# A change to a kernel

A Trainium2 kernel in raw Bass. Each change is traced through the code before it is run; then its result is given, and at the end why.

## The inputs

From the reference program:

~~~python
kernel_name = 'mk_gnn_ffn_d4_gnn_r16_923d71'
~~~

The reference program's inputs, by name, type and shape:

~~~text
x: float32 [625, 512]
src: int32 [10000]
dst: int32 [10000]
edge_attr_128: float32 [10000, 128]
node_vec1: float32 [625, 1]
L0_gnn_eps: float32 []
L0_gnn_W1: float32 [512, 1024]
L0_gnn_b1: float32 [1024]
L0_gnn_g1: float32 [1024]
L0_gnn_be1: float32 [1024]
L0_gnn_W2: float32 [1024, 512]
L0_gnn_b2: float32 [512]
L0_gnn_g2: float32 [512]
L0_gnn_be2: float32 [512]
L0_ffn_router_w: float32 [512, 8]
L0_ffn_w1: float32 [8, 512, 128]
L0_ffn_b1: float32 [8, 128]
L0_ffn_w2: float32 [8, 128, 512]
L0_ffn_b2: float32 [8, 512]
L0_ffn_gamma: float32 [8, 512]
L0_ffn_beta: float32 [8, 512]
L1_gnn_We: float32 [3, 128, 512]
L1_gnn_be: float32 [3, 512]
L1_gnn_eps: float32 [3]
L1_gnn_W1: float32 [3, 512, 512]
L1_gnn_b1: float32 [3, 512]
L1_gnn_W2: float32 [3, 512, 512]
L1_gnn_b2: float32 [3, 512]
L1_gnn_gamma: float32 [3, 512]
L1_gnn_beta: float32 [3, 512]
L1_gnn_Wf: float32 [512, 512]
L1_gnn_bf: float32 [512]
L1_ffn_w_gating: float32 [512, 6]
L1_ffn_gamma: float32 [512]
L1_ffn_w1: float32 [6, 512, 128]
L1_ffn_w2: float32 [6, 128, 512]
L2_gnn_f_w1: float32 [64, 16]
L2_gnn_f_b1: float32 [16]
L2_gnn_f_w2: float32 [16, 16]
L2_gnn_f_b2: float32 [16]
L2_gnn_s1_w: float32 [4, 16, 512]
L2_gnn_s1_b: float32 [4, 512]
L2_gnn_b1_w: float32 [4, 16, 512]
L2_gnn_b1_b: float32 [4, 512]
L2_gnn_wq: float32 [4, 512, 512]
L2_gnn_bq: float32 [4, 512]
L2_gnn_wk: float32 [4, 512, 512]
L2_gnn_bk: float32 [4, 512]
L2_gnn_wv: float32 [4, 512, 512]
L2_gnn_bv: float32 [4, 512]
L2_gnn_wo: float32 [4, 512, 512]
L2_gnn_bo: float32 [4, 512]
L2_gnn_s2_w: float32 [4, 16, 512]
L2_gnn_s2_b: float32 [4, 512]
L2_gnn_b2_w: float32 [4, 16, 512]
L2_gnn_b2_b: float32 [4, 512]
L2_gnn_m_w1: float32 [4, 512, 512]
L2_gnn_m_b1: float32 [4, 512]
L2_gnn_m_w2: float32 [4, 512, 512]
L2_gnn_m_b2: float32 [4, 512]
L2_ffn_router_w: float32 [64, 512]
L2_ffn_bias_corr: float32 [64]
L2_ffn_Wg: float32 [64, 512, 160]
L2_ffn_Wu: float32 [64, 512, 160]
L2_ffn_Wd: float32 [64, 160, 512]
L2_ffn_sWg: float32 [512, 512]
L2_ffn_sWu: float32 [512, 512]
L2_ffn_sWd: float32 [512, 512]
L3_gnn_W1: float32 [512, 512]
L3_gnn_b1: float32 [512]
L3_gnn_W2: float32 [512, 512]
L3_gnn_b2: float32 [512]
L3_ffn_gate_w: float32 [512, 8]
L3_ffn_gate_b: float32 [8]
L3_ffn_w1: float32 [8, 512, 1024]
L3_ffn_b1: float32 [8, 1024]
L3_ffn_w2: float32 [8, 1024, 512]
L3_ffn_b2: float32 [8, 512]
~~~

## The kernel

This version passes the check below. Parts that the changes do not touch are left out, as marked.

~~~python
import concourse.bass as bass
from concourse import mybir
from contextlib import ExitStack
F32 = mybir.dt.float32
BF16 = mybir.dt.bfloat16
F16 = mybir.dt.float16
I32 = mybir.dt.int32
U32 = mybir.dt.uint32
ALU = mybir.AluOpType
ACT = mybir.ActivationFunctionType
AX = mybir.AxisListType
N, E, D = 625, 10000, 512
R = 125
T = N // R
PARTS = ((0, 112), (112, R))
EC = E // R
HF = 313
NP = 2 * HF
KD = D // 128
# ... lines 20 to 28 left out
    def mark(self, ins):
        ins.then_inc(self.sem, 1)
        self.n += 1
    def wait(self):
        self.engine.wait_ge(self.sem, self.n)
    def link(self, ins):
        self.mark(ins)
        self.wait()
class Ring:
    def __init__(self, readers, sems, slots):
        self.readers, self.sems, self.slots = readers, sems, slots
# ... lines 40 to 53 left out
        last = nc.tensor.matmul(out, lhs(k), rhs(k), start=(k == 0), stop=(k == nk - 1))
# ... lines 55 to 67 left out
    def sems(self, *names):
        return [self.ctx.enter_context(self.nc.semaphore(n)) for n in names]
# ... lines 70 to 110 left out
    for _, by_name in retired:
# ... lines 112 to 114 left out
    for ctx, _ in retired:
# ... lines 116 to 133 left out
def edges_block(nc, p, b, A):
# ... lines 135 to 141 left out
    G, NG, NB = 10, EC // 10, T
    KR, RG, RR, LG = 6, 4, 3, 4
    groups = NSLOT // RG
    qt = b.QT[:, :, :].rearrange("p k n -> p (k n)")
    hf = b.H[:, :, :].rearrange("p t d -> p (t d)")
    def chunk(g):
        at = 8192 + 3968 * (g % 2)
# ... lines 149 to 162 left out
    with nc.Block(no_gpsimd_drain=True) as block:
# ... lines 164 to 179 left out
        def _(pool):
# ... lines 181 to 185 left out
            nc.gpsimd.affine_select(out=b.tri[:, :], in_=b.tri[:, :], compare_op=ALU.is_gt, fill=0.0,
                                    base=0, pattern=[[1, 128]], channel_multiplier=-1).then_inc(s["constants"], 1)
# ... lines 188 to 190 left out
            nc.gpsimd.affine_select(out=b.ident[:, :], in_=b.ident[:, :], compare_op=ALU.not_equal, fill=1.0,
                                    base=0, pattern=[[-1, 128]], channel_multiplier=1).then_inc(s["pool_done"], 1)
# ... lines 193 to 206 left out
        def _(pe):
# ... lines 208 to 213 left out
            for g in range(NG):
                place_hot, _, fields = chunk(g)
# ... lines 216 to 252 left out
        def _(dve):
# ... lines 254 to 290 left out
            step = 1
# ... lines 292 to 322 left out
            for g in range(NG):
                place_hot, slot_hot, fields = chunk(g)
# ... lines 325 to 424 left out
def l0_gnn_block(nc, p, b, A):
# ... lines 426 to 429 left out
    W1 = b.W[:, 0:4096].rearrange("p (k n) -> p k n", k=KD)
    W2 = b.W[:, 4096:8192].rearrange("p (k n) -> p k n", k=H1)
    C = b.col_of
    with nc.Block(no_gpsimd_drain=True) as block:
# ... lines 434 to 454 left out
        def _(dve):
# ... lines 456 to 475 left out
            rest, rounded = b.V[0:96, 0, :], b.V[0:96, 1, 0:256].bitcast(BF16)
# ... lines 477 to 591 left out
def l0_ffn_block(nc, p, b, A):
# ... lines 593 to 597 left out
    NE, TD = 8, 3
    GA = 3 * R
    TP = T - TD
    TL = 2
    BETA_BANKS = (0, 1, 2, 3, 0)
    BETA_ORDER = (2, 3, 4, 0, 1)
    W1 = b.W[:, 0:4096].rearrange("p (e k f) -> p e k f", e=NE, k=KD)
    W2 = b.W[:, 4096:8192].rearrange("p (e n) -> p e n", e=NE)
# ... lines 606 to 609 left out
    with nc.Block(no_gpsimd_drain=True) as block:
# ... lines 611 to 710 left out
        def _(pool):
            pool.wait_ge(p.f0_gamma, 32)
            for e in range(NE):
                first = TL if e == NE - 1 else 0
# ... lines 715 to 841 left out
def l1_gnn_block(nc, p, b, A, hb):
# ... lines 843 to 856 left out
    NL, GR, HR, PR, G = 3, 12, 8, 3, 4
# ... lines 858 to 860 left out
    W1 = b.W[:, w0 + 512:w0 + 2560].rearrange("p (k n) -> p k n", k=KD)
    W2 = b.W[:, w0 + 2560:w0 + 4608].rearrange("p (k n) -> p k n", k=KD)
# ... lines 863 to 868 left out
    pf = b.P[:, :, :].rearrange("p t n -> p (t n)")
# ... lines 870 to 873 left out
    NE, NF = 6, 64
# ... lines 875 to 898 left out
    with nc.Block(no_gpsimd_drain=True) as block:
        @block.sync
        def _(sp):
# ... lines 902 to 952 left out
            for n in range(2):
                sp.wait_ge(s["affine_zero"], n + 1)
                for part in range(2):
                    at = 1024 * n + 512 * part
# ... lines 957 to 992 left out
        def _(pe):
# ... lines 994 to 1001 left out
            def first(layer, m, bank, group, half):
# ... lines 1003 to 1065 left out
            def next_condition(t):
# ... lines 1067 to 1072 left out
                for i in range(2):
                    last = nc.tensor.matmul(b.ps[0:R, COND[t][i], :], b.GT[32 * i:32 * i + 32, t * R:(t + 1) * R],
                                            b.affine[0][32 * i:32 * i + 32, i * D:(i + 1) * D], start=True, stop=True,
                                            tile_position=(32 * i, 0))
# ... lines 1077 to 1586 left out
def l2_gnn_block(nc, p, b, A):
# ... lines 1588 to 1593 left out
    NL, NH = 4, 4
    NJ = NH * T
    Wq, Wk, Wv, Wo, M1, M2 = (b.W[:, 2048 * i:2048 * (i + 1)].rearrange("p (k n) -> p k n", k=KD) for i in range(6))
    P = [b.P[0:R, u, :] for u in range(5)]
    ht = b.HT[:, :, :].rearrange("p k n -> p (k n)")
# ... lines 1599 to 1604 left out
    QA, TL = (20, 21, 22, 25), (16, 17)
# ... lines 1606 to 1613 left out
    with nc.Block(no_gpsimd_drain=True) as block:
# ... lines 1615 to 1647 left out
        def _(pool):
            def add_row(layer, n, t):
                pool.wait_ge(s["y_ready"], norm(layer, n, t))
                at, done = (512, s["bo_added"]) if n == 0 else (1024, s["mb2_added"])
# ... lines 1652 to 1663 left out
        def _(pe):
# ... lines 1665 to 1670 left out
            def cond(layer, n, t):
# ... lines 1672 to 1675 left out
                for a in range(2):
                    last = nc.tensor.matmul(b.ps[0:R, 6 + a, :], b.GT[32 * a:32 * a + 32, t * R:(t + 1) * R],
                                            b.affine[n][32 * a:32 * a + 32, a * D:(a + 1) * D], start=True, stop=True,
                                            tile_position=(32 * a, 0))
# ... lines 1680 to 1831 left out
        def _(act):
            def plus_one(layer, n):
                act.wait_ge(p.g2_affine[n], 32 * (layer + 1))
                nc.scalar.activation(b.affine[n][0:32, 0:D], b.affine[n][0:32, 0:D], ACT.Identity,
                                     bias=b.ident[0:32, 16:17]).then_inc(s["plus_one"], 1)
# ... lines 1837 to 1921 left out
        def _(dve):
# ... lines 1923 to 1926 left out
            def last_norm(t):
                c.wait()
# ... lines 1929 to 1934 left out
            def norm_second(layer, n, t):
                c.wait()
# ... lines 1937 to 1946 left out
            def attention_added(layer, t):
                dve.wait_ge(s["o_mm"], T * layer + t + 1)
                dve.wait_ge(s["bo_added"], T * layer + t + 1)
                v.tensor_tensor(b.H[0:R, t, :], b.H[0:R, t, :], b.ps[0:R, 5, :], ALU.add).then_inc(s["h1_added"], 1)
# ... lines 1951 to 1958 left out
            def value_out(layer, t):
# ... lines 1960 to 1962 left out
                v.tensor_tensor(b.V[0:R, t, :], b.ps[0:R, 5 - t % 2, :], b.RB[0:R, 0:D], ALU.add).then_inc(s["v_out"], 1)
# ... lines 1964 to 1973 left out
            for layer in range(NL):
# ... lines 1975 to 1977 left out
                for m in range(NH):
                    dve.wait_ge(s["q_mm"], NH * layer + m + 1)
# ... lines 1980 to 1983 left out
                for i in range(NJ):
                    t = i // NH
                    if i < NH:
                        dve.wait_ge(s["qb_mm"], NH * layer + i + 1)
# ... lines 1988 to 2014 left out
                norm_first(4, b.H)
                norm_second(layer, 1, 4)
                norm_third(layer, 1, 4)
                for t in range(T):
# ... lines 2019 to 2022 left out
                    else:
                        norm_first(t, b.H)
                        norm_second(layer + 1, 0, t)
                        norm_third(layer + 1, 0, t)
# ... lines 2027 to 2039 stand in the diff
    pf, lf = (x[:, :, :].rearrange("p t n -> p (t n)") for x in (b.P, b.LOGC))
    ht, vf = (x[:, :, :].rearrange("p t n -> p (t n)") for x in (b.HT, b.V))
    TE = T * NE
    def table(at, n=TE):
        return pf[0:R, at:at + n]
    def by_tile(x):
        return x.rearrange("p (t e) -> p t e", t=T)
    picks = table(0, K * TE)
    scores, biased, masked = (by_tile(table(1920 + TE * i)) for i in range(3))
    found, found_int = table(2880, T * K), table(2912, T * K).bitcast(I32)
    in_slot_int, slot_int = (table(2944 + 32 * i, T * K).bitcast(I32) for i in range(2))
    in_slot, slot = (table(3008 + 32 * i, T * K) for i in range(2))
    group_pick = table(2880, TG * T * NG).rearrange("p (k t g) -> p k t g", k=TG, t=T)
    hot = b.RB[0:R, 512:512 + TE]
    prod = ht[0:R, 2560:2560 + K * TE]
    up = [vf[:, 384 * i:384 * (i + 1)] for i in range(2)]
    value, value_int = lf[0:R, 512:512 + T * K], lf[0:R, 544:544 + T * K].bitcast(I32)
# ... lines 2057 to 2066 stand in the diff
        @block.sync
        def _(sp):
            clear_retired(sp, retired)
# ... lines 2070 to 2087 stand in the diff
            for x in (*r.in_rows[0:4], vf[:, 375:384], vf[:, 634:2048]):
                nc.gpsimd.memset(x, 0.0).then_inc(s["cleared"], 1)
            for j, (m, lo, hi) in enumerate(units):
                pool.wait_ge(s["read"], 2 * (j + 1))
                nc.gpsimd.tensor_tensor(b.HT[:, m, lo:hi], b.HT[:, m, lo:hi], up[j % 2][:, 0:hi - lo], ALU.mult)\
                    .then_inc(s["hidden"], 1)
            pool.wait_ge(s["hidden"], len(units))
# ... lines 2095 to 2097 left out
            for sl in range(r.GR):
                r.gather(pool, sl)
        @block.tensor
        def _(pe):
            def unit(j):
# ... lines 2103 to 2105 left out
                for i, done in ((0, s["gate_mm"]), (1, s["up_mm"])):
                    matmul_rows(nc, b.ps[:, 2 * (j % 2) + i, 0:hi - lo], lambda k: sW[i][:, k, m * 128:(m + 1) * 128],
                                lambda k: b.XT[:, k, lo:hi], KD).then_inc(done, 1)
# ... lines 2109 to 2131 left out
            pe.wait_ge(s["slots"], 1)
            nc.tensor.matmul(b.ps[0:NE, 4, 2:3], b.tri[0:NE, 0:NE], slots, start=True, stop=True)\
                .then_inc(s["first_mm"], 1)
            unit(5)
            pe.wait_ge(s["first"], 1)
            nc.tensor.matmul(by_tile(b.ps[0:R, 6, 0:TE]), b.ones[0:NE, 0:R],
                             diag.unsqueeze(1).to_broadcast([NE, T, NE]), start=False, stop=True).then_inc(s["placed"], 1)
            pe.wait_ge(s["behind"], 1)
            nc.tensor.matmul(b.ps[:, 4, 128:128 + NH], b.ones[0:NE, :], behind, start=True, stop=True)\
                .then_inc(s["expert_mm"], 1)
            unit(6)
# ... lines 2143 to 2152 stand in the diff
        @block.scalar
        def _(act):
            act.wait_ge(s["logits"], 1)
            nc.scalar.activation(scores, by_tile(b.ps[0:R, 7, 0:TE]), ACT.Sigmoid).then_inc(s["scores"], 1)
            for j, (m, lo, hi) in enumerate(units):
                act.wait_ge(s["gate_mm"], j + 1)
                nc.scalar.activation(b.HT[:, m, lo:hi], b.ps[:, 2 * (j % 2), 0:hi - lo], ACT.Silu).then_inc(s["read"], 1)
                act.wait_ge(s["up_mm"], j + 1)
# ... lines 2161 to 2165 left out
        def _(dve):
# ... lines 2167 to 2169 left out
            group, gh = b.gate_tmp[0:R, :, :], b.gate_hot[0:R, :, :]
            def tops_of(x):
                for t in range(T):
                    c.mark(v.max(tops[0:R, t, :], x[:, t, :]))
                c.wait()
                for t in range(T):
                    c.mark(v.max_index(idx[0:R, t, :], tops[0:R, t, :], x[:, t, :]))
                c.wait()
# ... lines 2178 to 2191 left out
            c.wait()
# ... lines 2193 to 2199 left out
            c.wait()
# ... lines 2201 to 2203 left out
            c.wait()
            tops_of(masked)
            for k in range(K):
                c.mark(v.tensor_tensor(by_tile(picks[:, k * TE:(k + 1) * TE]),
                                       b.iota[0:R, 0:NE].unsqueeze(1).to_broadcast(wide),
                                       idxf[0:R, :, k:k + 1].to_broadcast(wide), ALU.is_equal))
            c.wait()
            v.reduce_sum(hot, picks.rearrange("p (k a) -> p a k", k=K), AX.X).then_inc(s["hot"], 1)
            c.link(v.tensor_tensor(by_place(prod), by_place(picks),
                                   over_places(scores.rearrange("p t e -> p (t e)")), ALU.mult))
            c.link(v.reduce_sum(r.gates, prod.rearrange("p (a e) -> p a e", e=NE), AX.X))
            c.link(v.reduce_sum(b.few[0:R, 0, 0:T], r.gates.rearrange("p (k t) -> p t k", k=K), AX.X))
            c.link(v.tensor_scalar(b.few[0:R, 0, 0:T], b.few[0:R, 0, 0:T], 1e-20, None, ALU.add))
            c.link(v.reciprocal(b.few[0:R, 1, 0:T], b.few[0:R, 0, 0:T]))
# ... lines 2218 to 2254 stand in the diff
            dve.wait_ge(s["table_mm"], T * K)
            c.link(v.tensor_scalar(row_float, b.ps[:, 7, 0:NU], float(NOWHERE), None, ALU.add))
            v.tensor_copy(b.slot_row[:, 0:NU], row_float).then_inc(s["row"], 1)
            dve.wait_ge(s["row"], 1)
            v.tensor_scalar(b.slot_node[:, 0:NU], b.slot_row[:, 0:NU], 1023 + NOWHERE, None, ALU.bitwise_and)\
# ... lines 2260 to 2264 left out
class Route:
    def __init__(self, nc, b, A, ne, k, ns, rows):
        self.nc, self.b, self.A = nc, b, A
        self.ne, self.k, self.ns, self.rows = ne, k, ns, rows
    def expert(self, sp, sl):
        return sp.value_load(self.b.slot_expert[0:1, sl:sl + 1], min_val=0, max_val=self.ne - 1)
    def weights(self, name, e):
        return self.A[name][bass.ds(e, 1), :, :].rearrange("a p n -> p (a n)")
    def gather(self, pool, sl):
        self.nc.gpsimd.indirect_dma_start(
            self.in_rows[sl % self.GR], None, self.b.node_rows,
            bass.IndirectOffsetOnAxis(ap=self.b.slot_node[:, sl:sl + 1], axis=0), bounds_check=N - 1,
            oob_is_err=False).then_inc(self.arrived[sl % self.GR], 16)
    def scatter(self, pool, sl, out, done):
        self.nc.gpsimd.indirect_dma_start(
# ... lines 2280 to 2303 stand in the diff
        super().__init__(nc, b, A, *args)
        self.w_first = [b.W[:, 4096 * u:4096 * (u + 1)] for u in range(2)]
        self.w_second = [b.W[:, 8192 + 4096 * u:8192 + 4096 * (u + 1)] for u in range(2)]
        self.bias = [b.lcols[:, 0:8], b.lcols[:, 8:16]]
        self.in_rows = b.gathered
        self.gates = b.LOGC[:, :, :].rearrange("p t n -> p (t n)")[0:R, 608:608 + T * self.k]
    def load_first(self, sp, sl):
        u = sl % 2
        e = self.expert(sp, sl)
        sp.dma_start(self.w_first[u], self.weights("L3_ffn_w1", e)).then_inc(self.w1_in[u], 16)
        sp.dma_start(self.bias[u], self.weights("L3_ffn_b1", e)).then_inc(self.w1_in[u], 16)
    def load_second(self, sp, sl):
        u = sl % 2
        sp.dma_start(self.w_second[u], self.weights("L3_ffn_w2", self.expert(sp, sl))).then_inc(self.w2_in[u], 16)
# ... lines 2318 to 2324 stand in the diff
                   "d_mm", "y_mm", "copied")
    w_in, arrived, rows = r.w_in, r.arrived, r.in_rows
    scattered = r.scattered = p.sems(*(f"f2_rows_out{u}" for u in range(YR)))
    p.g3_weights, p.g3_rows, p.f3_in = p.sems("g3_weights_in", "g3_rows_in", "f3_in")
    Wgu = [x.rearrange("p (k n) -> p k n", k=KD) for x in r.w_gu]
    ht = b.HT[:, :, :].rearrange("p k n -> p (k n)")
    xT = [ht[:, 512 * i:512 * (i + 1)].rearrange("p (k n) -> p k n", k=KD) for i in range(2)]
    hid = [ht[:, 1024 + HM * i:1024 + HM * (i + 1)] for i in range(4)]
    rest = [ht[:, 1536 + 128 * i:1664 + 128 * i] for i in range(2)]
# ... lines 2334 to 2360 stand in the diff
                pool.wait_ge(s["copied"], u + 1)
                r.scatter(pool, u, b.result[u % YR][:, :], scattered[u % YR])
            for u in range(NU + LAG):
                if u + GR < NU:
                    pool.wait_ge(s["x_mm"], u + 1)
                    r.gather(pool, u + GR)
                if u >= LAG:
                    scatter(u - LAG)
        @block.tensor
        def _(pe):
            def rows_transposed(u):
                pe.wait_ge(arrived[u % GR], 16 * (u // GR + 1))
                if u:
                    pe.wait_ge(s["xt_ready"], u)
                for k in range(KD):
                    last = nc.tensor.transpose(b.ps[:, 0, k * 128:(k + 1) * 128],
                                               rows[u % GR][:, k * 128:(k + 1) * 128], b.ident[:, :])
# ... lines 2378 to 2423 stand in the diff
                if u + 1 < NU:
# ... lines 2425 to 2438 stand in the diff
                act.wait_ge(s["x_mm"], u + 1)
                if u >= 2:
                    act.wait_ge(s["gu_mm"], u - 1)
                nc.scalar.activation(xT[u % 2], b.ps[:, 0, :].rearrange("p (k n) -> p k n", k=KD), ACT.Copy)\
                    .then_inc(s["xt_ready"], 1)
            rows_out(0)
            for u in range(NU):
                if u + 1 < NU:
                    rows_out(u + 1)
                act.wait_ge(s["gu_mm"], u + 1)
                if u >= 2:
                    act.wait_ge(s["h_ready"], 2 * (u - 1))
                nc.scalar.activation(sil[u % 2], b.ps[:, 1 + u % 2, 0:HE], ACT.Silu).then_inc(s["silu"], 1)
# ... lines 2452 to 2481 stand in the diff
                    v.tensor_tensor(hid[u % 4], sil[u % 2][:, 0:HM], b.ps[:, 1 + u % 2, HE:HE + HM], ALU.mult)\
                        .then_inc(s["h_ready"], 1)
                    if g >= 2:
                        dve.wait_ge(s["rest_mm"], g - 1)
                    v.tensor_tensor(rest[g % 2][:, at:at + 32], sil[u % 2][:, HM:HE],
                                    b.ps[:, 1 + u % 2, HE + HM:2 * HE], ALU.mult).then_inc(s["h_ready"], 1)
    close_retired(retired)
def l3_block(nc, p, b, A, r2, r3):
    retired = retire(p)
    NE, K, NS, K2 = r3.ne, r3.k, r3.ns, r2.k
# ... lines 2492 to 2498 left out
    r3.w1_in, r3.w2_in = p.sems("f3_w1_in0", "f3_w1_in1"), p.sems("f3_w2_in0", "f3_w2_in1")
    r3.arrived = p.sems(*(f"f3_rows_in{u}" for u in range(r3.GR)))
    r3.last_gate, r3.last_node = b.smax[:, 0:1], b.smax[:, 1:2]
    p.f3_stored, p.f3_b2 = p.sems("f3_rows_stored", "f3_b2_in")
    W1, W2 = (x[:, :, :].rearrange("p t n -> p (t n)")[:, 0:2048].rearrange("p (k n) -> p k n", k=KD)
# ... lines 2504 to 2507 left out
    lf = b.LOGC[:, :, :].rearrange("p t n -> p (t n)")
# ... lines 2509 to 2513 left out
    slots, slots_int, slots_sh = lf[0:NE, 1152:1153], lf[0:NE, 1154:1155].bitcast(I32), lf[0:NE, 1156:1157].bitcast(I32)
    base, ends = lf[0:NE, 1158:1159], lf[0:NE, 1160:1161]
    diag, behind = lf[0:NE, 1216:1216 + NE], lf[0:NE, 1280:1280 + NS]
    place_hot = [lf[0:R, 1408 + 128 * i:1536 + 128 * i] for i in range(T * K)]
    slot_value = [lf[0:R, 2688 + 18 * i:2688 + 18 * i + NS] for i in range(T * K)]
    row_float = lf[:, 1312:1312 + NS]
# ... lines 2520 to 2523 left out
    found, in_slot, slot = (lf[0:R, 3040 + 12 * i:3040 + 12 * i + T * K] for i in range(3))
    found_int, in_slot_int, slot_int = (lf[0:R, 3076 + 12 * i:3076 + 12 * i + T * K].bitcast(I32) for i in range(3))
    hot = lf[0:R, 1340:1340 + TE]
    logits, gates = b.logits[0:R, :, :], b.gates[0:R, :, :]
    tops, idx, idxf = b.top_val, b.top_idx, b.top_idxf
    B2_BANKS = (2, 3, 4, 6, 7)
    with nc.Block(no_gpsimd_drain=True) as block:
        @block.sync
        def _(sp):
            for u in range(len(r2.scattered)):
                sp.wait_ge(r2.scattered[u], 16 * len(range(u, r2.ns, len(r2.scattered))))
# ... lines 2535 to 2546 left out
            for t in range(T):
                sp.wait_ge(s["yn_ready"], t + 1)
                for lo, hi in PARTS:
                    sp.dma_start(b.node_rows[t * R + lo:t * R + hi, :], b.XN[lo:hi, t, :]).then_inc(p.f3_stored, 16)
            sp.wait_ge(s["summed"], T * K2)
            sp.wait_ge(s["expert"], 1)
# ... lines 2553 to 2555 left out
            sp.wait_ge(p.f3_stored, 32 * (T + K))
            sp.wait_ge(s["row"], 1)
        @block.gpsimd
        def _(pool):
# ... lines 2560 to 2565 left out
            pool.wait_ge(p.g3_rows, 16)
            nc.gpsimd.tensor_tensor(b.RB[:, 0:D], b.RB[:, 0:D], b.RB[:, D:2 * D], ALU.add).then_inc(s["row_summed"], 1)
            pool.wait_ge(s["row_summed"], 1)
            for t in range(T):
                pool.wait_ge(s["xn_ready"], t + 1)
                nc.gpsimd.tensor_tensor(b.X[0:R, t, :], b.X[0:R, t, :], b.RB[0:R, 0:D], ALU.add).then_inc(s["biased"], 1)
            pool.wait_ge(p.f3_stored, 32 * (T + K))
# ... lines 2573 to 2576 left out
        def _(pe):
# ... lines 2578 to 2600 left out
            def scored(t):
                pe.wait_ge(s["yt_ready"], t + 1)
                matmul_rows(nc, b.ps[0:R, 4, t * NE:(t + 1) * NE], lambda k: b.XT[:, k, t * R:(t + 1) * R],
                            lambda k: b.router[:, k * NE:(k + 1) * NE], KD).then_inc(s["logits"], 1)
# ... lines 2605 to 2609 left out
            pe.wait_ge(p.g3_weights, 32)
# ... lines 2611 to 2654 left out
            pe.wait_ge(s["slots"], 1)
            nc.tensor.matmul(b.ps[0:NE, 5, 2:3], b.tri[0:NE, 0:NE], slots, start=True, stop=True).then_inc(s["base_mm"], 1)
            pe.wait_ge(s["base"], 1)
            nc.tensor.matmul(by_tile(b.ps[0:R, 0, 0:TE]), b.ones[0:NE, 0:R],
                             diag.unsqueeze(1).to_broadcast([NE, T, NE]), start=False, stop=True).then_inc(s["placed"], 1)
# ... lines 2660 to 2667 left out
            for j in range(T * K):
                pe.wait_ge(s["place_hot"], 2 * (j + 1) + 1)
# ... lines 2670 to 2767 left out
            v.tensor_copy(slots, slots_sh).then_inc(s["slots"], 1)
# ... lines 2769 to 2774 left out
            v.tensor_scalar(diag, b.ident[0:NE, 0:NE], base, 128.0, ALU.mult, ALU.mult).then_inc(s["base"], 1)
# ... lines 2776 to 2789 left out
            v.tensor_copy(b.slot_expert[:, 0:NS], b.slot_weight[:, 0:NS]).then_inc(s["expert"], 1)
# ... lines 2791 to 2816 left out
def l3_routed_block(nc, p, b, A, r, out):
    NS, U, GR, YR, H2 = r.ns, 2, r.GR, 4, 2 * D // 128
# ... lines 2819 to 2827 left out
    W1 = [x.rearrange("p (k n) -> p k n", k=KD) for x in r.w_first]
    W2 = [x.rearrange("p (k n) -> p k n", k=H2) for x in r.w_second]
    ht = b.HT[:, :, :].rearrange("p k n -> p (k n)")
    xT = [ht[:, 512 * i:512 * (i + 1)].rearrange("p (k n) -> p k n", k=KD) for i in range(2)]
    hT = [ht[:, 1024 * (i + 1):1024 * (i + 2)].rearrange("p (k n) -> p k n", k=H2) for i in range(2)]
    with nc.Block(no_gpsimd_drain=True) as block:
        @block.sync
        def _(sp):
# ... lines 2836 to 2842 left out
            for t in range(T):
                for k in range(r.k):
                    at = 1024 * (k + 1) + t * R
# ... lines 2846 to 2895 left out
        def _(act):
            for sl in range(NS):
                u = sl % U
                act.wait_ge(w1_in[u], 32 * (sl // U + 1))
                for m in range(H2):
                    act.wait_ge(s["hidden_mm"], sl * H2 + m + 1)
                    if m == 0 and sl >= 2:
                        act.wait_ge(s["y_mm"], sl - 1)
# ... lines 2904 to 2906 left out
        def _(dve):
# ... lines 2908 to 2915 left out
            for sl in range(NS):
# ... lines 2917 to 2928 left out
                dve.wait_ge(s["y_mm"], sl + 1)
                if sl >= YR:
                    dve.wait_ge(scattered[sl % YR], 16 * (sl // YR))
# ... lines 2932 to 2940 left out
def build(nc, A, out, hb, route2, route3):
    ctx = ExitStack()
    with ctx:
# ... lines 2944 to 2946 left out
        b.ps = ctx.enter_context(nc.psum_tensor("ps", [128, 8, 512], F32))
        b.slot = lambda j: b.ps[:, 2 * j:2 * j + 2, :]
        b.X = sb("X", [128, T, D])
        b.XN = sb("XN", [128, T, D])
        b.H = sb("H", [128, T, D])
        b.V = sb("V", [128, T, D])
        b.XT = sb("XT", [128, KD, NP])
        b.HT = sb("HT", [128, 8, NP])
# ... lines 2955 to 2957 left out
        b.LOGC = sb("LOGC", [128, T, NP])
        b.P = sb("P", [128, T, NP])
        b.W = sb("W", [128, 16384])
        b.RB = sb("RB", [128, 2048])
        b.ident, b.tri = sb("ident", [128, 128]), sb("tri", [128, 128])
        b.ones = sb("ones", [128, 128])
        b.iota = sb("iota", [128, 640])
# ... lines 2965 to 2969 left out
        b.col_of, at = {}, 0
# ... lines 2971 to 2983 left out
        b.router = b.RB[:, 1536:1792]
        b.logits, b.gates = sb("logits", [128, T, 8]), sb("gates", [128, T, 8])
# ... lines 2986 to 2998 left out
        pf, lf = (x[:, :, :].rearrange("p t n -> p (t n)") for x in (b.P, b.LOGC))
# ... lines 3000 to 3006 left out
        b.slot_node, b.slot_row, b.slot_expert = (lf[:, 128 * i:128 * i + 122].bitcast(I32) for i in range(3))
        b.slot_weight = lf[:, 384:384 + 122]
        b.node_rows = hb
        b.EAT = b.W[:, 0:NSLOT * 128]
        ht = b.HT[:, :, :].rearrange("p k n -> p (k n)")
        b.PT = ht[:, 0:T * NP].rearrange("p (t n) -> p t n", t=T)
        b.affine = [b.W[:, 14336 + 1024 * n:14336 + 1024 * (n + 1)] for n in range(2)]
        at = [0]
# ... lines 3015 to 3022 left out
        b.slot_int = take(4 * NSLOT).bitcast(I32).rearrange("p (a j) -> p a j", a=4)
# ... lines 3024 to 3036 left out
def _layout(inputs):
# ... lines 3038 to 3051 left out
        for at in (0, 32):
# ... lines 3053 to 3058 left out
    out = {
# ... lines 3060 to 3097 left out
        "L2_ffn_Wd_rest": a["L2_ffn_Wd"][:, 128:160, :],
# ... lines 3099 to 3101 left out
def kernel(**inputs):
    import numpy as np
    import concourse.bacc as bacc
    from concourse.bass_utils import run_bass_kernel_spmd
    nc = bacc.Bacc("TRN2", target_bir_lowering=False, num_devices=1)
    arrays = {f"in_{k}": v for k, v in _layout(inputs).items()}
    A = {k[3:]: nc.dram_tensor(k, v.shape, mybir.dt.from_np(v.dtype), kind="ExternalInput").ap()
         for k, v in arrays.items()}
# ... lines 3110 to 3116 stand in the diff
    build(nc, A, out, hb, *routes)
    r = run_bass_kernel_spmd(nc, [arrays], core_ids=[0])
    got = np.asarray(r.results[0]["out"])
    return got.reshape(R, T, D).transpose(1, 0, 2).reshape(N, D)
~~~

## The check

Each version is built for the chip and then run in the instruction-level simulator with its race detector on. The run must end, and the outputs must be finite and agree with the reference within bounds. A version can fail by a data race, a semaphore race, a deadlock, NaN or inf, wrong values, a read of memory that it has not written, or a refusal by the build. The simulator fills memory that was never written with NaN and refuses most reads of bytes that still belong to an earlier tile.

## Change 1, to the kernel above

~~~diff
--- before.py
+++ after.py
@@ -2027,13 +2027,13 @@
     close_retired(retired)
 def l2_experts_block(nc, p, b, A, r):
     retired = retire(p)
-    NE, NG, TG, K, NU, NH = r.ne, 8, 4, r.k, r.ns, 2 * r.ns
+    NE, NG, TG, K, NU, NH = r.ne, 8, 4, r.k, r.ns, 4 * r.ns
     RING = 6
     s = semaphores(p, "f2", "chain", "logits", "scores", "gate_mm", "up_mm", "silu", "read", "hidden", "hot", "counted",
                    "slots", "first_mm", "first", "behind", "placed", "expert_mm", "expert", "place_hot", "table_mm", "node",
                    "row", "down_mm", "added", "numbered", "values", "cleared", "order", "used")
     r.w_in = p.sems(*(f"f2_w_in{u}" for u in range(r.WR)))
-    r.rest_in = p.sems(*(f"f2_rest_in{u}" for u in range(r.RR)))
+    r.rest_in = p.sems(*(f"f2_rest_in{u}" for u in range(2)))
     r.arrived = p.sems(*(f"f2_rows_in{u}" for u in range(r.GR)))
     sW = [b.W[:, 2048 * i:2048 * (i + 1)].rearrange("p (k n) -> p k n", k=KD) for i in range(3)]
     units = [(m, lo, hi) for m in range(KD) for lo, hi in ((0, 3 * R), (3 * R, N))]
@@ -2057,10 +2057,17 @@
     slots, slots_int, slots_sh = lf[0:NE, 1152:1153], lf[0:NE, 1154:1155].bitcast(I32), lf[0:NE, 1156:1157].bitcast(I32)
     first, ends = lf[0:NE, 1158:1159], lf[0:NE, 1160:1161]
     diag, behind = lf[0:NE, 1216:1216 + NE], lf[0:NE, 1280:1280 + NH]
-    place_hot = [lf[0:R, 1408 + 64 * i:1472 + 64 * i] for i in range(RING)]
-    slot_value = [lf[0:R, 1792 + 128 * i:1792 + 128 * i + NH] for i in range(RING)]
-    order, order_int = lf[:, 2560:2560 + NH], lf[:, 2752:2752 + NH].bitcast(I32)
-    row_float = lf[:, 2912:2912 + NU]
+    place_hot = [lf[0:R, 1472 + 32 * i:1504 + 32 * i] for i in range(RING)]
+    slot_value = [lf[0:R, 1664 + 192 * i:1664 + 192 * i + NH] for i in range(RING)]
+    order, order_int = lf[:, 2816:2816 + NH], ht[:, 4480:4480 + NH].bitcast(I32)
+    row_float = lf[:, 3000:3000 + NU]
+    owner = ht[:, 4672:4672 + NH]
+    clipped, has_rows, is_new = (pf[:, at:at + NH] for at in (1920, 2240, 2560))
+    changed = vf[:, 2048:2048 + 4 * (NU - r.WR)]
+    def by_quarter(x):
+        return x.rearrange("p (j u) -> p j u", j=4)
+    def in_steps(i):
+        return r.steps.rearrange("p (u i j) -> p i j u", i=2, j=4)[:, i, :, :]
     tops, idx, idxf = b.top_val, b.top_idx, b.top_idxf
     DOWN = (0, 1, 2, 3, 5)
     with nc.Block(no_gpsimd_drain=True) as block:
@@ -2070,18 +2077,19 @@
             sp.wait_ge(p.f2_stored, 32 * T)
             sp.wait_ge(s["expert"], 1)
             sp.wait_ge(s["used"], 1)
+            r.step_registers = [[sp.alloc_register(f"step{i}_{j}") for j in range(8)] for i in range(r.WR)]
             for u in range(r.early):
-                for h in range(2):
-                    r.load_weights(sp, u, h)
+                step = r.read_step(sp, u)
+                for j in range(4):
+                    if u == 1 and j == 2:
+                        sp.wait_ge(s["up_mm"], len(units))
+                    r.load_main(sp, u, j, step)
             sp.wait_ge(s["row"], 1)
         @block.gpsimd
         def _(pool):
             nc.gpsimd.iota(value_int, pattern=[[1024, K], [R, T]], base=1024 - NOWHERE, channel_multiplier=1)\
                 .then_inc(s["numbered"], 1)
-            nc.gpsimd.iota(order_int[:, 0:NU], pattern=[[1, NU]], base=0, channel_multiplier=0).then_inc(s["order"], 1)
-            nc.gpsimd.iota(order_int[:, NU:NH - 1], pattern=[[1, NU // 4], [NU // 4, 4]], base=NU, channel_multiplier=0)\
-                .then_inc(s["order"], 1)
-            nc.gpsimd.iota(order_int[:, NH - 1:NH], pattern=[[1, 1]], base=NH - 1, channel_multiplier=0)\
+            nc.gpsimd.iota(order_int, pattern=[[NU, 4], [1, NU // r.WR], [NU // r.WR, r.WR]], base=0, channel_multiplier=0)\
                 .then_inc(s["order"], 1)
             pool.wait_ge(s["numbered"], 1)
             nc.gpsimd.tensor_copy(value, value_int).then_inc(s["values"], 1)
@@ -2143,10 +2151,10 @@
             unit(7)
             for j in range(T * K):
                 pe.wait_ge(s["place_hot"], 2 * (j + 1))
-                for h in range(2):
-                    last = nc.tensor.matmul(b.ps[64 * h:64 * h + 64, 7, 0:NU], place_hot[j % RING],
+                for h in range(4):
+                    last = nc.tensor.matmul(b.ps[32 * h:32 * h + 32, 7, 0:NU], place_hot[j % RING],
                                             slot_value[j % RING][:, NU * h:NU * (h + 1)], start=(j == 0),
-                                            stop=(j == T * K - 1), tile_position=(0, 64 * h))
+                                            stop=(j == T * K - 1), tile_position=(0, 32 * h))
                 last.then_inc(s["table_mm"], 1)
             for t in range(T):
                 down(t)
@@ -2218,37 +2226,43 @@
             c.link(v.tensor_tensor(by_place(r.gates), by_place(r.gates),
                                    b.few[0:R, 1, 0:T].unsqueeze(1).to_broadcast([R, K, T]), ALU.mult))
             dve.wait_ge(s["counted"], 1)
-            c.link(v.tensor_scalar(slots, b.ps[0:NE, 4, 0:1], 63.0, None, ALU.add))
+            c.link(v.tensor_scalar(slots, b.ps[0:NE, 4, 0:1], 31.0, None, ALU.add))
             c.link(v.tensor_copy(slots_int, slots))
-            c.link(v.tensor_scalar(slots_sh, slots_int, 6, None, ALU.arith_shift_right))
+            c.link(v.tensor_scalar(slots_sh, slots_int, 5, None, ALU.arith_shift_right))
             v.tensor_copy(slots, slots_sh).then_inc(s["slots"], 1)
             dve.wait_ge(s["slots"], 1)
-            dve.wait_ge(s["order"], 3)
+            dve.wait_ge(s["order"], 1)
             c.mark(v.tensor_copy(order, order_int))
             dve.wait_ge(s["first_mm"], 1)
             c.link(v.tensor_copy(first, b.ps[0:NE, 4, 2:3]))
-            v.tensor_scalar(diag, b.ident[0:NE, 0:NE], first, 64.0, ALU.mult, ALU.mult).then_inc(s["first"], 1)
+            v.tensor_scalar(diag, b.ident[0:NE, 0:NE], first, 32.0, ALU.mult, ALU.mult).then_inc(s["first"], 1)
             c.link(v.tensor_tensor(ends, first, slots, ALU.add))
             v.tensor_scalar(behind, order[0:NE, :], ends, None, ALU.is_ge).then_inc(s["behind"], 1)
             dve.wait_ge(s["placed"], 1)
             c.link(v.tensor_tensor(by_place(prod), by_place(picks), over_places(b.ps[0:R, 6, 0:TE]), ALU.mult))
             c.link(v.reduce_sum(found, prod.rearrange("p (a e) -> p a e", e=NE), AX.X))
             c.link(v.tensor_copy(found_int, found))
-            c.mark(v.tensor_scalar(in_slot_int, found_int, 63, None, ALU.bitwise_and))
-            c.link(v.tensor_scalar(slot_int, found_int, 6, None, ALU.arith_shift_right))
+            c.mark(v.tensor_scalar(in_slot_int, found_int, 31, None, ALU.bitwise_and))
+            c.link(v.tensor_scalar(slot_int, found_int, 5, None, ALU.arith_shift_right))
             c.mark(v.tensor_copy(in_slot, in_slot_int))
             c.link(v.tensor_copy(slot, slot_int))
             dve.wait_ge(s["expert_mm"], 1)
-            c.link(v.tensor_scalar(b.slot_weight[:, 0:NH], b.ps[:, 4, 128:128 + NH], float(NE - 1), None, ALU.min))
-            v.tensor_copy(b.slot_expert[:, 0:NH], b.slot_weight[:, 0:NH]).then_inc(s["expert"], 1)
-            dve.wait_ge(s["expert"], 1)
-            c.link(v.tensor_scalar(b.slot_weight[:, 0:NH], b.ps[:, 4, 128:128 + NH], float(NE), None, ALU.is_lt))
-            v.tensor_copy(r.slot_used, b.slot_weight[:, 0:NH]).then_inc(s["used"], 1)
+            c.link(v.tensor_copy(owner, b.ps[:, 4, 128:128 + NH]))
+            c.mark(v.tensor_scalar(clipped, owner, float(NE - 1), None, ALU.min))
+            c.mark(v.tensor_scalar(has_rows, owner, float(NE), None, ALU.is_lt))
+            c.mark(v.tensor_tensor(by_quarter(changed), by_quarter(owner)[:, :, r.WR:NU], by_quarter(owner)[:, :, 0:NU - r.WR],
+                                   ALU.not_equal))
+            c.wait()
+            v.tensor_copy(in_steps(0), by_quarter(clipped)).then_inc(s["expert"], 1)
+            c.link(v.tensor_copy(is_new, has_rows))
+            c.link(v.tensor_tensor(by_quarter(is_new)[:, :, r.WR:NU], by_quarter(has_rows)[:, :, r.WR:NU],
+                                   by_quarter(changed), ALU.mult))
+            v.tensor_copy(in_steps(1), by_quarter(is_new)).then_inc(s["used"], 1)
             dve.wait_ge(s["values"], 1)
             for j in range(T * K):
                 if j >= RING:
                     dve.wait_ge(s["table_mm"], j - RING + 1)
-                v.tensor_scalar(place_hot[j % RING], b.iota[0:R, 0:64], in_slot[:, j:j + 1], None, ALU.is_equal)\
+                v.tensor_scalar(place_hot[j % RING], b.iota[0:R, 0:32], in_slot[:, j:j + 1], None, ALU.is_equal)\
                     .then_inc(s["place_hot"], 1)
                 v.tensor_scalar(slot_value[j % RING], order[0:R, :], slot[:, j:j + 1], value[:, j:j + 1],
                                 ALU.is_equal, ALU.mult).then_inc(s["place_hot"], 1)
@@ -2280,24 +2294,34 @@
             self.rows, bass.IndirectOffsetOnAxis(ap=self.b.slot_row[:, sl:sl + 1], axis=0), out, None,
             bounds_check=1024 * (self.k + 1) - 1, oob_is_err=False).then_inc(done, 16)
 class ExpertSlots(Route):
-    WR, RR, GR, GU, early = 8, 2, 8, KD * 320, 2
+    WR, GR, GU, early = 3, 8, KD * 320, 2
     def __init__(self, nc, b, A, *args):
         super().__init__(nc, b, A, *args)
-        at = [1792 * ((u + 4) % self.WR) for u in range(self.WR)]
-        self.w_all = [b.W[:, x:x + 1792] for x in at]
-        self.w_gu = [b.W[:, x:x + self.GU] for x in at]
-        self.w_down = [b.W[:, x + self.GU:x + 1792] for x in at]
-        self.w_rest = [b.W[:, 14336 + 1024 * g:15360 + 1024 * g] for g in range(self.RR)]
-        self.slot_used = b.LOGC[:, :, :].rearrange("p t n -> p (t n)")[:, 1024:1024 + 2 * self.ns].bitcast(I32)
+        xn, hf, vf = (x[:, :, :].rearrange("p t n -> p (t n)") for x in (b.XN, b.H, b.V))
+        xt, ht = (x[:, :, :].rearrange("p k n -> p (k n)") for x in (b.XT, b.HT))
+        pf, lf = (x[:, :, :].rearrange("p t n -> p (t n)") for x in (b.P, b.LOGC))
+        homes = [(b.W, 7168), (b.W, 8960), (b.W, 10752), (b.W, 12544),
+                 (xn, 0), (b.W, 14336), (b.W, 0), (b.W, 1792),
+                 (xt, 0), (ht, 2880), (b.W, 3584), (b.W, 5376)]
+        self.w_all = [x[:, at:at + 1792] for x, at in homes]
+        self.w_gu = [x[:, at:at + self.GU] for x, at in homes]
+        self.w_down = [x[:, at + self.GU:at + 1792] for x, at in homes]
+        self.w_rest = [x[:, at:at + 512] for x, at in ((pf, 2048), (pf, 2560), (hf, 2048), (vf, 2048))]
+        self.steps = lf[:, 640:640 + 8 * self.ns].bitcast(I32)
         self.in_rows = [*b.gathered, *(b.V[:, t, :] for t in range(4))]
-        self.gates = b.LOGC[:, :, :].rearrange("p t n -> p (t n)")[0:R, 576:576 + T * self.k]
-    def load_weights(self, sp, u, h):
-        sl, home, q = self.ns * h + u, (2 * u + h) % self.WR, 32 * (u % 4)
-        e = self.expert(sp, sl)
-        used = sp.value_load(self.slot_used[0:1, sl:sl + 1], min_val=0, max_val=1)
-        sp.dma_start(self.w_all[home], self.weights("L2_ffn_Wgud", e), cond=used).then_inc(self.w_in[home], 16)
-        sp.dma_start(self.w_rest[u // 4 % self.RR][q:q + 32, 512 * h:512 * (h + 1)], self.weights("L2_ffn_Wd_rest", e),
-                     cond=used).then_inc(self.rest_in[u // 4 % self.RR], 16)
+        self.gates = lf[0:R, 576:576 + T * self.k]
+    def read_step(self, sp, u):
+        regs = self.step_registers[u % self.WR]
+        sp.load(regs, self.steps[0:1, 8 * u:8 * u + 8])
+        return [sp.snap(x, min_val=0, max_val=self.ne - 1 if i < 4 else 1) for i, x in enumerate(regs)]
+    def load_main(self, sp, u, j, step):
+        home = 4 * (u % self.WR) + j
+        sp.dma_start(self.w_all[home], self.weights("L2_ffn_Wgud", step[j]), cond=step[4 + j])\
+            .then_inc(self.w_in[u % self.WR], 16)
+    def load_rest(self, sp, u, j, step):
+        q = 32 * (u % 3)
+        sp.dma_start(self.w_rest[j][q:q + 32, :], self.weights("L2_ffn_Wd_rest", step[j]), cond=step[4 + j])\
+            .then_inc(self.rest_in[u // 3 % 2], 16)
 class WideExpertSlots(Route):
     GR, early = 4, 2
     def __init__(self, nc, b, A, *args):
@@ -2318,7 +2342,7 @@
 def l2_routed_blocks(nc, p, b, A, r):
     retired = retire(p)
     HE, HM = 160, 128
-    NU, WR, RR, GR, YR, LAG = r.ns, r.WR, r.RR, r.GR, 4, 6
+    NU, WR, GR, YR, LAG = r.ns, r.WR, r.GR, 4, 5
     W1 = b.H[:, :, :].rearrange("p t n -> p (t n)")[:, 0:2048]
     W2 = b.P[:, :, :].rearrange("p t n -> p (t n)")[:, 0:2048]
     s = semaphores(p, "f2x", "x_mm", "xt_ready", "gu_mm", "silu", "h_ready", "h_mm", "ht_ready", "rest_mm", "rest_ready",
@@ -2334,27 +2358,35 @@
     sil = [ht[:, 1792 + HE * i:1792 + HE * (i + 1)] for i in range(2)]
     hT = [ht[:, 2112 + 128 * i:2240 + 128 * i] for i in range(4)]
     restT = [ht[:, 2624 + 128 * i:2752 + 128 * i] for i in range(2)]
-    HALF = (slice(0, 64), slice(64, 128))
-    def members(g):
-        return min(4, NU - 4 * g)
-    def ends_group(u):
-        return u % 4 == 3 or u == NU - 1
+    QUARTER = [slice(32 * j, 32 * j + 32) for j in range(4)]
     with nc.Block(no_gpsimd_drain=True) as block:
         @block.sync
         def _(sp):
-            sp.dma_start(W1[:, :], A["L3_gnn_W12"][:, 0:2048]).then_inc(p.g3_weights, 16)
-            sp.dma_start(W2[:, :], A["L3_gnn_W12"][:, 2048:4096]).then_inc(p.g3_weights, 16)
-            sp.dma_start(b.RB[:, 0:1024], A["L3_gnn_b12"].partition_broadcast(128)).then_inc(p.g3_rows, 16)
-            sp.dma_start(b.router[:, 0:KD * 8], A["L3_ffn_gate_w"]).then_inc(p.f3_in, 16)
-            sp.dma_start(b.RB[:, 1856:1864], A["L3_ffn_gate_b"].partition_broadcast(128)).then_inc(p.f3_in, 16)
+            steps = [r.read_step(sp, u) for u in range(WR)]
+            for j in range(4):
+                r.load_main(sp, r.early, j, steps[r.early])
+            for u in range(r.early):
+                for j in range(4):
+                    r.load_rest(sp, u, j, steps[u])
             clear_retired(sp, retired)
-            for u in range(r.early, NU):
-                if 2 * u >= WR:
-                    sp.wait_ge(s["d_mm"], u - WR // 2 + 1)
-                if u >= 4 * RR:
-                    sp.wait_ge(s["y_mm"], 4 * (u // 4 - RR + 1))
-                for h in range(2):
-                    r.load_weights(sp, u, h)
+            for u in range(WR, NU + 1):
+                if u < NU:
+                    sp.wait_ge(s["d_mm"], u - WR + 1)
+                    step = r.read_step(sp, u)
+                    for j in range(4):
+                        r.load_main(sp, u, j, step)
+                if u - 1 >= 3:
+                    sp.wait_ge(s["y_mm"], 3 * ((u - 1) // 3))
+                for j in range(4):
+                    r.load_rest(sp, u - 1, j, steps[-1])
+                if u < NU:
+                    steps.append(step)
+                if u == 8:
+                    sp.dma_start(W1[:, :], A["L3_gnn_W12"][:, 0:2048]).then_inc(p.g3_weights, 16)
+                    sp.dma_start(W2[:, :], A["L3_gnn_W12"][:, 2048:4096]).then_inc(p.g3_weights, 16)
+                    sp.dma_start(b.RB[:, 0:1024], A["L3_gnn_b12"].partition_broadcast(128)).then_inc(p.g3_rows, 16)
+                    sp.dma_start(b.router[:, 0:KD * 8], A["L3_ffn_gate_w"]).then_inc(p.f3_in, 16)
+                    sp.dma_start(b.RB[:, 1856:1864], A["L3_ffn_gate_b"].partition_broadcast(128)).then_inc(p.f3_in, 16)
         @block.gpsimd
         def _(pool):
             def scatter(u):
@@ -2378,46 +2410,45 @@
                 last.then_inc(s["x_mm"], 1)
             def gate_up(u):
                 pe.wait_ge(s["xt_ready"], u + 1)
-                for h in range(2):
-                    pe.wait_ge(w_in[(2 * u + h) % WR], 16 * ((2 * u + h) // WR + 1))
+                pe.wait_ge(w_in[u % WR], 64 * (u // WR + 1))
                 if u >= 2:
                     pe.wait_ge(s["h_ready"], 2 * (u - 1))
                 for k in range(KD):
-                    for h in range(2):
-                        last = nc.tensor.matmul(b.ps[HALF[h], 1 + u % 2, 0:2 * HE], xT[u % 2][:, k, HALF[h]],
-                                                Wgu[(2 * u + h) % WR][:, k, :], start=(k == 0), stop=(k == KD - 1),
-                                                tile_position=(0, 64 * h))
+                    for j in range(4):
+                        last = nc.tensor.matmul(b.ps[QUARTER[j], 1 + u % 2, 0:2 * HE], xT[u % 2][:, k, QUARTER[j]],
+                                                Wgu[4 * (u % WR) + j][:, k, :], start=(k == 0), stop=(k == KD - 1),
+                                                tile_position=(0, 32 * j))
                 last.then_inc(s["gu_mm"], 1)
             def rest_transposed(g):
-                pe.wait_ge(s["h_ready"], 2 * (4 * g + members(g)))
+                pe.wait_ge(s["h_ready"], 2 * (3 * g + 3))
                 if g:
                     pe.wait_ge(s["rest_ready"], g)
-                nc.tensor.transpose(b.ps[:, 3, 256:384], rest[g % 2], b.ident[:, :]).then_inc(s["rest_mm"], 1)
+                nc.tensor.transpose(b.ps[0:96, 3, 256:384], rest[g % 2][:, 0:96], b.ident[:, :]).then_inc(s["rest_mm"], 1)
             def hidden_transposed(u):
                 pe.wait_ge(s["h_ready"], 2 * (u + 1))
                 if u:
                     pe.wait_ge(s["ht_ready"], u)
-                if u % 4 == 0 and u:
-                    pe.wait_ge(s["rest_ready"], u // 4)
+                if u % 3 == 0 and u:
+                    pe.wait_ge(s["rest_ready"], u // 3)
                 nc.tensor.transpose(b.ps[:, 3, 128 * (u % 2):128 * (u % 2) + 128], hid[u % 4], b.ident[:, :])\
                     .then_inc(s["h_mm"], 1)
             def down(u):
                 pe.wait_ge(s["ht_ready"], u + 1)
                 if u >= 4:
                     pe.wait_ge(s["copied"], u - 3)
-                for h in range(2):
-                    last = nc.tensor.matmul(b.ps[HALF[h], 4 + u % 4, :], hT[u % 4][:, HALF[h]],
-                                            r.w_down[(2 * u + h) % WR], start=True, stop=False, tile_position=(0, 64 * h))
+                for j in range(4):
+                    last = nc.tensor.matmul(b.ps[QUARTER[j], 4 + u % 4, :], hT[u % 4][:, QUARTER[j]],
+                                            r.w_down[4 * (u % WR) + j], start=True, stop=False, tile_position=(0, 32 * j))
                 last.then_inc(s["d_mm"], 1)
             def rest_down(g):
                 pe.wait_ge(s["rest_ready"], g + 1)
-                pe.wait_ge(r.rest_in[g % RR], 32 * sum(members(i) for i in range(g % RR, g + 1, RR)))
-                for q in range(members(g)):
+                pe.wait_ge(r.rest_in[g % 2], 192 * (g // 2 + 1))
+                for q in range(3):
                     group = slice(32 * q, 32 * q + 32)
-                    for h in range(2):
-                        last = nc.tensor.matmul(b.ps[HALF[h], 4 + q, :], restT[g % 2][group, HALF[h]],
-                                                r.w_rest[g % RR][group, 512 * h:512 * (h + 1)], start=False, stop=True,
-                                                tile_position=(32 * q, 64 * h))
+                    for j in range(4):
+                        last = nc.tensor.matmul(b.ps[QUARTER[j], 4 + (3 * g + q) % 4, :], restT[g % 2][group, QUARTER[j]],
+                                                r.w_rest[j][group, :], start=False, stop=True,
+                                                tile_position=(32 * q, 32 * j))
                     last.then_inc(s["y_mm"], 1)
             rows_transposed(0)
             for u in range(NU + 1):
@@ -2425,14 +2456,14 @@
                     rows_transposed(u + 1)
                 if u:
                     hidden_transposed(u - 1)
-                    if ends_group(u - 1):
-                        rest_transposed((u - 1) // 4)
+                    if u % 3 == 0:
+                        rest_transposed(u // 3 - 1)
                 if u < NU:
                     gate_up(u)
                 if u:
                     down(u - 1)
-                    if ends_group(u - 1):
-                        rest_down((u - 1) // 4)
+                    if u % 3 == 0:
+                        rest_down(u // 3 - 1)
         @block.scalar
         def _(act):
             def rows_out(u):
@@ -2452,30 +2483,30 @@
         @block.vector
         def _(dve):
             v = nc.vector
-            for u in range(NU + 5):
+            for u in range(NU + 4):
                 if 0 <= u - 1 < NU:
                     q = u - 1
                     dve.wait_ge(s["h_mm"], q + 1)
-                    if ends_group(q):
-                        dve.wait_ge(s["rest_mm"], q // 4 + 1)
+                    if q % 3 == 2:
+                        dve.wait_ge(s["rest_mm"], q // 3 + 1)
                     if q >= 4:
                         dve.wait_ge(s["d_mm"], q - 3)
                     v.tensor_scalar(hT[q % 4], b.ps[:, 3, 128 * (q % 2):128 * (q % 2) + 128], 1.0, None, ALU.mult)\
                         .then_inc(s["ht_ready"], 1)
-                    if ends_group(q):
-                        g = q // 4
+                    if q % 3 == 2:
+                        g = q // 3
                         if g >= 2:
-                            dve.wait_ge(s["y_mm"], 4 * (g - 1))
-                        v.tensor_scalar(restT[g % 2], b.ps[:, 3, 256:384], 1.0, None, ALU.mult)\
+                            dve.wait_ge(s["y_mm"], 3 * (g - 1))
+                        v.tensor_scalar(restT[g % 2][0:96, :], b.ps[0:96, 3, 256:384], 1.0, None, ALU.mult)\
                             .then_inc(s["rest_ready"], 1)
-                if u >= 5:
-                    q = u - 5
-                    dve.wait_ge(s["y_mm"], 4 * (q // 4) + members(q // 4))
+                if u >= 4:
+                    q = u - 4
+                    dve.wait_ge(s["y_mm"], q + 1)
                     if q >= YR:
                         dve.wait_ge(scattered[q % YR], 16 * (q // YR))
                     v.tensor_scalar(b.result[q % YR][:, :], b.ps[:, 4 + q % 4, :], 1.0, None, ALU.mult).then_inc(s["copied"], 1)
                 if u < NU:
-                    g, at = u // 4, 32 * (u % 4)
+                    g, at = u // 3, 32 * (u % 3)
                     dve.wait_ge(s["silu"], u + 1)
                     if u >= 4:
                         dve.wait_ge(s["h_mm"], u - 3)
@@ -3110,7 +3141,7 @@
     out = nc.dram_tensor("out", (R, T * D), F32, kind="ExternalOutput").ap()
     hb = nc.dram_tensor("node_rows", (N, D), F32).ap()
     routes = []
-    for i, (ne, k, ns, size) in enumerate(((64, 6, 61, 64), (8, 2, 17, 128))):
+    for i, (ne, k, ns, size) in enumerate(((64, 6, 45, 32), (8, 2, 17, 128))):
         assert ns * 128 // size >= (k * N + ne * (size - 1)) // size
         rows = nc.dram_tensor(f"result_rows{i}", (1024 * (k + 1), D), F32).ap()
         routes.append((ne, k, ns, rows))
~~~

### Trace

1. The diff, in order.
- `l2_experts_block`: `NH = 4 * r.ns`, `rest_in` has 2 semaphores; the LOGC slices move, `order_int` and `owner` go to HT, `clipped`/`has_rows`/`is_new` to P, `changed` to V. SP loads steps into registers and issues `load_main` for u = 0, 1. One iota instead of three. The table matmul uses four 32-column tiles of bank 7. Constants 63/6/64 become 31/5/32, and DVE builds `steps`.
- `ExpertSlots`: WR 3, twelve homes over W, XN, XT and HT, `w_rest` in P, H and V.
- `l2_routed_blocks`: LAG 5, groups of 3, a new SP loop, quarter matmuls, `y_mm` and `rest_in` counts. The g3 loads move to u == 8.
- `kernel`: ns 45, size 32.

2. Sizes. K·N = 3750, and (3750 + 64·31)//32 = 179 against 45·4 = 180, so the assert holds. The LOGC row has 5·626 = 3130 columns. Slices: value 512-542, value_int 544-574, gates 576-606, steps 640-1000, slots 1152 on, diag 1216-1280, behind 1280-1460, place_hot 1472-1664, slot_value 1664-2816, order 2816-2996, row_float 3000-3045. None of these overlap.

3. Do the scratch slices overwrite live data? `prod` ends at 2560 + 1920 = 4480; `order_int` is 4480-4660 and `owner` 4672-4852, below 5008; the HT units end at 2504. P: `clipped` reuses scores (1920), `has_rows` biased (2240), `is_new` masked (2560-2740). Their printed readers are earlier DVE steps, and `found` starts at 2880. `changed` occupies V 2048-2216, while the pool memset ends at 2048. The slices are clean.

4. Slot order. The iota gives position 45j + 3a + b the value 45j + a + 15b, so all 180 logical slots appear once. `slot_value` compares `order` with `slot`, and `behind` compares the same `order` with `ends`, so rows and expert agree at each position. The shift 5, mask 31 and factor 32 agree. Four outputs at partitions 32h fill all 128 rows of bank 7 columns 0-45; K = 125 at tile (0, 32h) matches the output start. Each quadrant has its own `start` at j = 0, and the Trainium skill's PSUM page confines that clear to the quadrants written.

5. Steps. `c.link` closes `owner`; three marks and `c.wait()` close the next three. `in_steps(0)` maps (u, 0, j) to columns 8u + j and `in_steps(1)` to 8u + 4 + j, which `read_step` reads as four experts and four conditions. `is_new` is copied, linked, then rewritten for u >= 3 and linked. SP waits on both `expert` and `used` before loading. The step is ordered.

6. Does a skipped load keep the right weights? Position u skips when `owner` equals that of u − 3. Home 4·(u%3)+j and rest rows 32·(u%3) repeat at exactly that distance. If the owner is unused (64), nothing loads; for example j = 3, b = 2 covers logical slots 165-179, so home 11 (W 5376-7168) may keep old weights. `L2 gnn` views of W to 12288 cover it, and the `w_rest[3]` rows lie in V[4], which `value_out` addresses for rows 0-125. Old finite data feeds only rows whose scatter index is out of bounds. No NaN follows from the printed lines.

7. Early loads. u = 0 takes W 7168-14336, above sW's 6144. u = 1 takes XN 0, W 14336, and, for j = 2, 3, W 0-3584 after `up_mm` >= 8. Matmuls complete in order, so the gate weights are finished too. XN: SP first waits for all `f2_stored`; some experts lines that could name XN are left out. u = 2 (XT, HT 2880-4672, W 3584-7168) loads in the next block, where `restT` ends at 2880.

8. Main and rest rings. At u = 3 SP waits d_mm >= 1, loads main 3, then rest 2. At u = 4 it waits d_mm >= 2, loads main 4, then y_mm >= 3 for rest 3. At u = 45 it waits y_mm >= 42 for rest 44 with `steps[-1]` = step 44. PE iteration 3 runs gate_up(3), down(2), rest_down(0), needing rest_in[0] >= 192 = 3·4·16; rest 0, 1, 2 were issued by then. Group 2 needs 384, and its loads start after y_mm >= 6, so no foreign increment can meet the first wait. w_in waits 64 per unit, and the next four follow d_mm. Can SP block PE? gate_up(7) needs main 7, which waits d_mm >= 5 after rest 5 (y_mm >= 3); both precede PE iteration 7. There is no cycle.

9. Registers. `read_step(u)` rewrites set u%3; the pending rest load uses set (u−1)%3, so a stale alias cannot reach it. Whether SP has room for 24 registers plus snaps is not shown.

10. Bank 3. hidden_transposed(2), rest_transposed(0): DVE at q = 2 waits h_mm 3 and rest_mm 1 before reading. hidden_transposed(3) waits ht_ready 3 and rest_ready 1. The transpose of `rest[:, 0:96]` yields 96 rows, `restT[0:96]` is written, and groups 0, 32, 64 are read. No unwritten row is touched.

11. Banks 4-7. down(u) waits copied >= u − 3; unit 4 needs copy 0, which DVE makes at its u = 4 after y_mm >= 1 from PE iteration 3. At DVE u = 7, q = 3 needs y_mm 4 from PE iteration 6; that needs rest_ready 2, given at DVE u = 6. down(5) needs copied 2 (DVE u = 5), needing only h_mm 5. The last, u = 48, copies q = 44 with y_mm 45 from rest_down(14) at PE u = 45. rest_down's bank 4 + (3g+q)%4 equals its unit's bank, so within one rest_down different row tiles go to different banks; a later group meets a bank again only after down(u)'s wait for copied >= u − 3. rest[g%2] is reused at g >= 2 after rest_mm g − 1, and restT after y_mm 3(g − 1).

12. Pool. scatter(0) comes at pool u = 5 after x_mm >= 6, from PE iteration 4; copy 4 at DVE u = 8 needs it. The last scatter is u = 49 − 5 = 44. `r2.scattered` totals use ns = 45 and still match. The moved g3 loads write H 0-2048, P 0-2048 and RB; `w_rest` uses columns from 2048 up in H and P.

13. Forecast. No fault was found in the printed lines. The riskiest new access is the overwrite of rest homes in P, H and V, closed by `sp.wait_ge(s["y_mm"], 3 * ((u - 1) // 3))`. What remains is hidden use of XN, H[4] or LOGC 640-1000, and the register load's acceptance by the build. A pass is expected.

Verdict before the run: it passes the check (chance of passing: 77 in 100).

### Result

The version passed the check. It also gave the right result on a Trainium2 chip.

## Why change 1 passed

A near version produced NaN or inf:

~~~text
NonfiniteError: result_rows0 has 344064 nan elements, 100%
~~~

From that version to this one:

~~~diff
--- before.py
+++ after.py
@@ -2064,5 +2064,5 @@
     owner = ht[:, 4672:4672 + NH]
     clipped, has_rows, is_new = (pf[:, at:at + NH] for at in (1920, 2240, 2560))
-    changed = pf[:, 2944:2944 + 4 * (NU - r.WR)]
+    changed = vf[:, 2048:2048 + 4 * (NU - r.WR)]
     def by_quarter(x):
         return x.rearrange("p (j u) -> p j u", j=4)
~~~

The easiest place to break is the home of the new `changed`: 4·(45 − 3) = 168 columns, written on all 128 partitions while the routing tables in P are still live.

The order in the code is fixed. `c.link(v.tensor_copy(slot, slot_int))` fills `slot`, `changed` is written after it, and the `place_hot` loop then reads `in_slot[:, j:j + 1]` and `slot[:, j:j + 1]`. In P, `in_slot` holds 3008–3038 and `slot` 3040–3070. The near version's `pf[:, 2944:2944 + 4 * (NU - r.WR)]` covers 2944–3112, so both become 0/1 flags.

Each flag is the same on every partition, because `owner` is. Each of the 30 steps of the table loop (four matmuls, one per quarter) therefore adds all 125 nodes' values into one place, and the other places keep 0. Every scatter row is then out of bounds and dropped under `oob_is_err=False`. `result_rows0` stays unwritten, and the simulator fills unwritten memory with NaN. That is the likely path: 344064 = 112·6·512, the size of one read of 112 nodes over six choices, though that reading line is left out.

The passing line puts `changed` at V 2048–2216, beyond the memset's end at 2048 and clear of every table the loop still reads. The deciding rule, that a live value must not be overwritten before its last read, comes from the code's order and column ranges. On a chip the near version would still route rows wrongly (not run).

The trace in hindsight. Step 3 decided it: it ranged `changed` at V 2048–2216 against the memset, though it never listed `in_slot` and `slot` at P 3008–3070, the tables at stake. Step 11 is false in "needing only h_mm 5": at DVE u = 5 copy 1 also waits `y_mm` >= 2, and q = 4 waits `d_mm` >= 1. Steps 7 and 9 left XN's other users and the register room open, and the pass settles both for this version, as it settles step 13's doubt over H[4] and LOGC 640–1000.

To carry over. When a change adds a scratch slice inside a buffer that already holds routing tables, list every table in that column range with its first write and its last read, and check that the slice's first write comes after that last read, or the slice's last read before that first write.
